# A change to a kernel

A Trainium2 kernel in raw Bass. Each change is traced through the code before it is run; then its result is given, and at the end why.

## The inputs

The reference program's inputs, by name, type and shape:

~~~text
x: float32 [1, 256, 512]
ctx_2048: float32 [1, 4096, 512]
L0_xattn_wq: float32 [512, 2048]
L0_xattn_wk: float32 [512, 512]
L0_xattn_wv: float32 [512, 512]
L0_xattn_wo: float32 [2048, 512]
L0_xattn_wk_ctx: float32 [512, 512]
L0_xattn_wv_ctx: float32 [512, 512]
L0_xattn_q_norm_w: float32 [128]
L0_xattn_k_norm_w: float32 [128]
L0_attn_W_in: float32 [2320, 512]
L0_attn_conv_w: float32 [1280, 4]
L0_attn_conv_b: float32 [1280]
L0_attn_dt_bias: float32 [16]
L0_attn_A_log: float32 [16]
L0_attn_D: float32 [16]
L0_attn_norm_weight: float32 [1024]
L0_attn_W_out: float32 [512, 1024]
L0_ffn_gate_w: float32 [512, 32]
L0_ffn_wg: float32 [32, 512, 192]
L0_ffn_wu: float32 [32, 512, 192]
L0_ffn_wd: float32 [32, 192, 512]
L0_ffn_sg: float32 [512, 384]
L0_ffn_su: float32 [512, 384]
L0_ffn_sd: float32 [384, 512]
~~~

## The kernel

This version passes the check below. Parts that the changes do not touch are left out, as marked.

~~~python
import numpy as np
import concourse.bass as bass
from concourse import mybir
F32 = mybir.dt.float32
F32R = mybir.dt.float32r
ALU = mybir.AluOpType
ACT = mybir.ActivationFunctionType
AX = mybir.AxisListType.X
P = 128
L, DM = 256, 512
TT = L // P
KD = DM // P
TC = 4096
NH, NKV, HD = 16, 4, 128
REP = NH // NKV
TK = TC + L
KTILES = TK // P
CH = 512
SCALE = 1.0 / float(np.sqrt(HD))
BATCH = 256
NBATCH = TC // BATCH
BT = BATCH // P
MASKED = -3.0e38
DI, NS, MH, MP = 1024, 128, 16, 64
DX = DI + 2 * NS
DCONV = 4
NCT = DX // P
DPROJ = 2 * DI + 2 * NS + MH
NE, FE, TOPK, FS = 32, 192, 6, 384
NFS = FS // P
NFT = NFS + NE * FE // P
class Line:
    def __init__(self, nc, ctx, name):
        self.sem = ctx.enter_context(nc.semaphore("done_" + name))
        self.count = 0
        self.steps = []
        self.waited = {}
    def wait(self, *tokens):
        for t in flat(tokens):
            sem, value = t
            if self.waited.get(id(sem), 0) < value:
                self.waited[id(sem)] = value
                self.steps.append(lambda e, s=sem, v=value: e.wait_ge(s, v))
    def put(self, issue, *tokens):
        self.wait(*tokens)
        self.steps.append(issue)
    def do(self, issue, *tokens):
        self.wait(*tokens)
        self.count += 1
        self.steps.append(lambda e: issue(e).then_inc(self.sem, 1))
        return (self.sem, self.count)
    def last(self):
        return (self.sem, self.count) if self.count else None
    def dma(self, out, in_, arrived, *tokens):
        self.wait(*tokens)
        arrived.count += 16
        self.steps.append(lambda e: e.dma_start(out, in_).then_inc(arrived.sem, 16))
        return (arrived.sem, arrived.count)
    def run(self, engine):
        for step in self.steps:
            step(engine)
class Arrival:
    def __init__(self, nc, ctx, name):
        self.sem = ctx.enter_context(nc.semaphore("dma_" + name))
        self.count = 0
def flat(tokens):
    for t in tokens:
        if t is None:
            continue
        if isinstance(t, list):
            yield from flat(t)
        else:
            yield t
class Region:
    def __init__(self, nc, base, size):
        self.nc, self.base, self.size, self.used = nc, base, size, 0
    def take(self, name, shape, dtype=F32, parts=P):
        n = 4 * int(np.prod(shape))
        n = (n + 31) // 32 * 32
        assert self.used + n <= self.size, (name, self.used, n, self.size)
        t = self.nc.alloc_sbuf_tensor_at(name, [parts, *shape], dtype, offset=self.base + self.used)
        self.used += n
        return t
    def again(self):
        return Region(self.nc, self.base, self.size)
def build_program(nc, t):
    from contextlib import ExitStack
    ctx = ExitStack()
    with ctx:
        PE, DVE, ACTE, POOL, SP = (Line(nc, ctx, n) for n in ("pe", "dve", "act", "pool", "sp"))
        def arrival(name):
            return Arrival(nc, ctx, name)
        base = (nc.sbuf_base + 31) // 32 * 32
        sizes = dict(keep=12288, k=34816, v=34816, spare=16096, s01=34816, s23=34816, pt=12288, q=32768)
        region, at = {}, base
# ... lines 96 to 99 left out
        bank = [ctx.enter_context(nc.psum_tensor(f"bank{i}", [P, 512], F32)) for i in range(8)]
        bank_free = [[] for _ in range(8)]
        k_spill = nc.dram_tensor("k_spill", (NKV, 2, HD, TK), F32).ap()
        v_spill = nc.dram_tensor("v_spill", (NKV, 2, P, KTILES, HD), F32).ap()
        keep = region["keep"]
        x_sb = keep.take("x_sb", [TT, DM])
        ident = keep.take("ident", [P])
# ... lines 107 to 109 left out
        power = keep.take("power", [P])
# ... lines 111 to 121 left out
        gate_w = keep.take("gate_w", [KD, NE])
# ... lines 123 to 133 left out
        def layernorm_tile(tt, write_to, ready, eps, x):
            a = DVE.do(lambda e: e.bn_stats(stats[:, tt, :], x[:, tt, :]), ready)
            b = DVE.do(lambda e: e.bn_aggr(moments[:, tt, :], stats[:, tt, :]), a)
            c = DVE.do(lambda e: e.tensor_scalar(shifted[:, tt, :], moments[:, tt, 1:2], eps, None, ALU.add), b)
            d = POOL.do(lambda e: e.tensor_tensor(rstd[:, tt, :], shifted[:, tt, :], power[:, 0:1], ALU.pow), c, consts)
            return DVE.do(lambda e: e.tensor_scalar(write_to[:, tt, :], x[:, tt, :], moments[:, tt, 0:1],
                                                    rstd[:, tt, :], ALU.subtract, ALU.mult), d)
        def transpose_tile(tt, src, ready, copies):
            b = 6 + tt
            PE.wait(ready, consts, bank_free[b])
            for k in range(KD):
                tr = lambda e, k=k: e.transpose(bank[b][:, k * P:(k + 1) * P], src[:, tt, k * P:(k + 1) * P], ident[:, :])
                done = PE.do(tr) if k == KD - 1 else PE.put(tr)
            got = copies(tt, bank[b], done)
            bank_free[b] = [got]
            return got
# ... lines 150 to 165 left out
        NCR = 3
# ... lines 167 to 187 left out
        def load_ctx(b):
            if b < NBATCH:
                ctx_loaded[b] = SP.dma(ctx_raw[b % NCR][:, :, :, :], t["ctx"][:, b * BT:(b + 1) * BT], ctx_in[b % NCR],
                                       ctx_read.get(b - NCR))
# ... lines 192 to 197 left out
        NW = 6
        w_loaded, w_split, w_split_read = {}, {}, {}
        def load_w(c):
            if c < NW:
                w_loaded[c] = SP.dma(w_raw[:, :, :], t["w_qkv"][:, c], w_raw_in, w_split.get(c - 1))
        load_w(0)
        for b in range(1, NCR):
            load_ctx(b)
        def split(dst_hi, dst_lo, src, ready, free=None):
            hi = ACTE.do(lambda e: e.copy(dst_hi, src), ready, free)
            lo = DVE.do(lambda e: e.tensor_tensor(dst_lo, src, dst_hi, ALU.subtract), hi, free)
            return [hi, lo]
        def split_w(c):
            if c < NW:
                z = c % 2
                w_split[c] = split(w_hl[z][:, 0], w_hl[z][:, 1], w_raw[:, :, :], w_loaded[c], w_split_read.get(c - 2))
                load_w(c + 1)
        NT = TC // P
# ... lines 216 to 220 left out
        def split_ctx(i):
            b, s, z = i // BT, i % BT, i % 2
            src = ctx_raw[b % NCR][:, s]
            hi = ACTE.do(lambda e: e.copy(ctx_hl[z][:, 0], src), ctx_loaded[b], hl_free[z])
            lo = POOL.do(lambda e: e.tensor_tensor(ctx_hl[z][:, 1], src, ctx_hl[z][:, 0], ALU.subtract), hi, hl_free[z])
            hl_done[i] = [hi, lo]
            if s == BT - 1:
                ctx_read[b] = [hi, lo]
                load_ctx(b + NCR)
# ... lines 230 to 232 left out
        def to_xnT(tt, src, ready):
            v = src[:, :].rearrange("p (k t) -> p k t", k=KD)
            return split(xnT[:, 0, :, tt * P:(tt + 1) * P], xnT[:, 1, :, tt * P:(tt + 1) * P], v, ready)
        H2 = HD // 2
        def rope_tables():
            for j in range(2):
                w = w_norm[:, j, :]
                for tt in range(TT):
                    POOL.do(lambda e, tt=tt, j=j, w=w: e.tensor_tensor(rope[:, tt, j, 0, :], rope_raw[:, tt, 0, :], w, ALU.mult), sides)
                    for a, b in ((0, H2), (H2, 0)):
                        done = POOL.do(lambda e, tt=tt, j=j, w=w, a=a, b=b: e.tensor_tensor(
                            rope[:, tt, j, 1, a:a + H2], rope_raw[:, tt, 1, a:a + H2], w[:, b:b + H2], ALU.mult), sides)
            return done
        def heads(ap):
            return ap.rearrange("p (h d) -> p h d", h=4)
        def per_head(ap, n=HD):
            return ap.unsqueeze(2).to_broadcast([P, 4, n])
        PROJ, TURN = 6, 7
# ... lines 251 to 253 left out
        NSTEP = NW * TT
        def own_project(n):
            c, tt = n // TT, n % TT
            PE.wait(w_split[c], xnT_done[tt], bank_free[PROJ])
            for k in range(KD):
                for m, (a, w) in enumerate([(0, 0), (0, 1), (1, 0)]):
                    mm = lambda e, a=a, w=w, k=k, m=m: e.matmul(bank[PROJ][:, :], xnT[:, a, k, tt * P:(tt + 1) * P], w_hl[c % 2][:, w, k, :],
                                                                start=k == 0 and m == 0, stop=k == KD - 1 and m == 2)
                    proj = PE.do(mm) if k == KD - 1 and m == 2 else PE.put(mm)
            w_split_read[c] = proj
            return proj
# ... lines 265 to 308 left out
        def spill(b, slot, k_ready, v_ready):
            spilled[b] = [
                SP.dma(k_spill[:, :, :, b * BATCH:(b + 1) * BATCH].rearrange("g l p t -> p g l t"), k_stage[slot][:, :, :, :].bitcast(F32), k_out[slot], k_ready),
                SP.dma(v_spill[:, :, :, b * BT:(b + 1) * BT, :].rearrange("g l p t d -> p g l (t d)"),
                       v_stage[slot][:, :, :, :, :].bitcast(F32).rearrange("p g l t d -> p g l (t d)"), v_out[slot], v_ready)]
            return spilled[b]
        def spill_self():
            b = NBATCH
            spilled[b] = []
            for j in range(2):
                spilled[b].append(SP.dma(k_spill[:, j, :, TC:TK].rearrange("g p t -> p g t"), k_self[j][:, :, :].bitcast(F32), arrival(f"k_self{j}"), self_done[0]))
                spilled[b] += [SP.dma(v_spill[:, j, :, b * BT + tt, :].rearrange("g p d -> p g d"),
                                      v_self[j][:, tt, :].bitcast(F32).rearrange("p (g d) -> p g d", g=NKV), arrival(f"v_self{j}{tt}"), self_done[1]) for tt in range(TT)]
# ... lines 322 to 324 left out
        PIECE = 1024
        NPIECE = -(-TK // PIECE)
# ... lines 327 to 329 left out
        def piece_batches(i):
            return [spilled[b] for b in range(i * PIECE // BATCH, min((i + 1) * PIECE, TK) // BATCH)]
        def load_k(g, i, free):
            lo, hi = i * PIECE, min((i + 1) * PIECE, TK)
            k_here[g, i] = SP.dma(kT[:, :, lo:hi].bitcast(F32), k_spill[g][:, :, lo:hi].rearrange("l p t -> p l t"), k_in[i], free, piece_batches(i))
        def load_v(g, i, free):
            lo, hi = i * PIECE // P, min((i + 1) * PIECE, TK) // P
            v_here[g, i] = SP.dma(vN[:, :, lo:hi, :].bitcast(F32).rearrange("p l t d -> p l (t d)"),
                                  v_spill[g][:, :, lo:hi, :].rearrange("l p t d -> p l (t d)"), v_in[i], free, piece_batches(i))
# ... lines 339 to 384 left out
        FIRST_OWN = 2
# ... lines 386 to 418 left out
        def finish_projections():
            turn(NT - 1)
            load_k(0, NPIECE - 2, stage1_done)
            while early:
                load, p = early.pop(0)
                load(0, p, stage1_done)
            load_v(0, NPIECE - 2, stage1_done)
# ... lines 426 to 428 left out
        NPT = 4
        sp = region["spare"]
        pT = [[reg.take(f"pT_hi{i}", [512], F32R), reg.take(f"pT_lo{i}", [512], F32R)] for i, reg in enumerate([region["pt"]] * 3 + [sp])]
        NCHK = TC // CH + 1
# ... lines 433 to 435 left out
        NEXP = 4
# ... lines 437 to 470 left out
        def exponentials(h, qt):
            r, z = 2 * (h % 2) + qt, h % 2
            expd[h, qt] = []
            m1 = DVE.do(lambda e: e.reduce_max(row_max[r][:, :], chunk_max[r][:, :], AX), maxed[h, qt])
            m2 = DVE.do(lambda e: e.tensor_scalar(neg_max[r][:, :], row_max[r][:, :], -SCALE, None, ALU.mult), m1, s_free[r])
            step = 1024
            def part(i):
                lo, hi = i * step, (i + 1) * step if i < NEXP - 1 else TK
                expd[h, qt].append((hi, ACTE.do(lambda e: e.activation(
                    s_buf[r][:, lo:hi], s_buf[r][:, lo:hi], ACT.Exp, bias=neg_max[r][:, 0:1], scale=SCALE,
                    accum_out=sums[z][:, qt, i:i + 1]), m2, small_free[z])))
            exp_parts.extend(lambda i=i: part(i) for i in range(NEXP))
        def exp_of(h, qt, kt):
            return next(tok for hi, tok in expd[h, qt] if (kt + 1) * P <= hi)
# ... lines 485 to 526 left out
        def invert_sums(h):
            z = h % 2
            r1 = DVE.do(lambda e: e.reduce_sum(den[z][:, :, 0], sums[z][:, :, :], AX), expd[h, 0][-1][1], expd[h, 1][-1][1])
            r2 = DVE.do(lambda e: e.reciprocal(rden[z][:, :, 0], den[z][:, :, 0]), r1, small_free[z])
            r3 = [DVE.do(lambda e, qt=qt: e.tensor_scalar(diag[z][:, qt, :], ident[:, :], rden[z][:, qt, 0:1], None, ALU.mult), r2) for qt in range(2)]
            inverted[h] = r3
        def spread_sums(h):
            z = h % 2
            b = pcount[0] % 3
            pcount[0] += 1
            r3 = inverted[h]
            spread = PE.do(lambda e: e.matmul(bank[b][:, 0:L], ones[:, :], diag[z][:, :, :].rearrange("p a b -> p (a b)"), start=True, stop=True), r3, bank_free[b])
            cp = ACTE.do(lambda e: e.copy(rden_all[z][:, :], bank[b][:, 0:L]), spread)
            bank_free[b] = [cp]
            spread_done[h] = cp
        def finish_head(h):
            z = h % 2
            o = DVE.do(lambda e: e.tensor_tensor(outT[:, h, :], bank[5 + z][:, 0:L], rden_all[z][:, :], ALU.mult), spread_done[h],
                       reads[h, KTILES // 2 - 1], [scored[h, qt, NCHK - 1] for qt in range(2)])
            bank_free[5 + z] = [o]
            small_free[z] = [o]
            return o
        NPAIR = KTILES // 2
        chunks = [(qt, c) for qt in range(2) for c in range(NCHK)]
        out_done = {}
        def score_some(h, todo, count):
            g = h // REP
            for _ in range(min(count, len(todo))):
                qt, c = todo.pop(0)
                score(h, qt, c)
                if c == NCHK - 1:
                    exponentials(h, qt)
                if h % REP == REP - 1 and qt == 1 and g + 1 < NKV:
                    if c % 2 == 1:
                        load_k(g + 1, c // 2, [scored[h, 1, c], scored[h, 0, c]])
                    elif c == NCHK - 1:
                        load_k(g + 1, c // 2, [scored[h, 1, c], scored[h, 0, c]])
# ... lines 564 to 571 left out
        LAG = 2
        INVERT_AT, SPREAD_AT = 6, 12
        behind = []
        def oldest():
            h, kk, products = behind.pop(0)
            products()
            g = h // REP
            if h % REP == REP - 1 and g + 1 < NKV and (kk % 4 == 3 or kk == NPAIR - 1):
                load_v(g + 1, kk // 4, reads[h, kk])
            if kk == NPAIR - 1:
                out_done[h] = finish_head(h)
# ... lines 583 to 627 left out
        def to_uT(tt, src, ready):
            return ACTE.do(lambda e: e.copy(uT[:, :, tt * P:(tt + 1) * P], src[:, :].rearrange("p (k t) -> p k t", k=KD)), ready, attention_over)
        for tt in range(TT):
# ... lines 631 to 641 left out
        PAD = DCONV - 1
# ... lines 643 to 658 left out
        cs = keep.take("cs", [TT, MH])
        ecs = keep.take("ecs", [MH])
        dec0 = keep.take("dec0", [MH])
# ... lines 662 to 664 left out
        NRAW, NHL = 5, 4
# ... lines 666 to 671 left out
        def load_e(j):
            if j < NFT:
                e_here[j] = SP.dma(e_raw[j % NRAW][:, :, :], t["experts"][j], e_in[j % NRAW], e_read.get(j - NRAW, wo_read))
# ... lines 675 to 682 left out
        z_bank = {0: 3, 1: 4}
        def project_z(tt, c):
            b = z_bank[c]
            PE.wait(uT_done[tt], w_in_here[2], bank_free[b])
            for k in range(KD):
                mm = lambda e, k=k: e.matmul(bank[b][:, :], uT[:, k, tt * P:(tt + 1) * P], w_z[:, k, c * 512:(c + 1) * 512],
                                             start=k == 0, stop=k == KD - 1)
                done = PE.do(mm) if k == KD - 1 else PE.put(mm)
            return done
        def gate_z(tt, c, ready):
            b = z_bank[c]
            got = ACTE.do(lambda e: e.activation(gate[:, tt, c * 512:(c + 1) * 512], bank[b][:, :], ACT.Silu), ready, attention_over)
            bank_free[b] = [got]
            gate_done.append(got)
# ... lines 697 to 700 left out
        for tt in range(TT):
# ... lines 702 to 709 left out
        bank_free[5] = [k1]
# ... lines 711 to 714 left out
        chain = {"at": k3}
        def step(issue, *more):
            def go():
                chain["at"] = DVE.do(issue, chain["at"], *more)
            return go
# ... lines 720 to 732 left out
        conv_free = [[] for _ in range(4)]
        def project_pair(n, lo, steps_of_dt):
            b = n % 3
            PE.wait(uT_done, w_in_here[0] if lo >= 8 else w_in_here[1], bank_free[b])
            for i in range(2):
                ct = lo + i
                for k in range(KD):
                    w = w_xb[:, k, (ct - 8) * P:(ct - 7) * P] if ct >= 8 else w_xa[:, k, ct * P:(ct + 1) * P]
                    mm = lambda e, i=i, w=w, k=k: e.matmul(bank[b][:, i * L:(i + 1) * L], w, uT[:, k, :], start=k == 0, stop=k == KD - 1)
                    done = PE.do(mm) if k == KD - 1 and i == 1 else PE.put(mm)
            cp = ACTE.do(lambda e: e.copy(x_pad[:, lo:lo + 2, PAD:], bank[b][:, :].rearrange("p (c t) -> p c t", c=2)), done, attention_over)
            bank_free[b] = [cp]
            tok = {}
            for j in range(DCONV):
                for ct in (lo, lo + 1):
                    z = 2 * (n % 2) + ct % 2
                    if j == 0:
                        tok[ct] = DVE.do(lambda e, ct=ct, z=z: e.tensor_scalar(conv_acc[z][:, :], x_pad[:, ct, 0:L], conv_w[:, ct, 0:1], None, ALU.mult),
                                         cp, pads, small, conv_free[z], attention_over)
                    else:
                        tok[ct] = DVE.do(lambda e, ct=ct, z=z, j=j: e.scalar_tensor_tensor(
                            out=conv_acc[z][:, :], in0=x_pad[:, ct, j:j + L], scalar=conv_w[:, ct, j:j + 1], in1=conv_acc[z][:, :],
                            op0=ALU.mult, op1=ALU.add), tok[ct])
                for _ in range(steps_of_dt):
                    if dt_chain:
                        dt_chain.pop(0)()
            for ct in (lo, lo + 1):
                z = 2 * (n % 2) + ct % 2
                xc_done[ct] = ACTE.do(lambda e, ct=ct, z=z: e.activation(xc[:, ct, :], conv_acc[z][:, :], ACT.Silu, bias=conv_b[:, ct:ct + 1]), tok[ct], attention_over)
                conv_free[z] = [xc_done[ct]]
            return done
        project_pair(0, 8, 1)
        project_pair(1, 0, 1)
        gate_z(1, 0, project_z(1, 0))
        project_pair(2, 2, 2)
        while dt_chain:
            dt_chain.pop(0)()
        dA_done = dt_done = chain["at"]
        gate_z(1, 1, project_z(1, 1))
        PE.wait(dA_done, bank_free[5])
        PE.put(lambda e: e.matmul(bank[5][:, 0:TT * MH], upto[:, :], dA.rearrange("p t h -> p (t h)"), start=True, stop=True))
        cs_mm = PE.do(lambda e: e.matmul(bank[5][:, 64:64 + MH], ones[:, :], dtb[8][:, 0, :], start=True, stop=True))
        cs_cp = DVE.do(lambda e: e.tensor_copy(cs[:, :, :].rearrange("p t h -> p (t h)"), bank[5][:, 0:TT * MH]), cs_mm)
        d0 = DVE.do(lambda e: e.tensor_tensor(dec0[:, :], bank[5][:, 64:64 + MH], cs[:, 0, :], ALU.subtract), cs_cp)
        bank_free[5] = [d0]
        project_pair(3, 4, 0)
        in_read = project_pair(4, 6, 0)
        turn_of = [0]
        def next_bank():
            turn_of[0] += 1
            return (turn_of[0] - 1) % 8
        gq = {}
        for tt in range(TT):
            span = slice(tt * P, (tt + 1) * P)
            b = next_bank()
            gm = PE.do(lambda e, span=span, b=b: e.matmul(bank[b][:, 0:P], xc[:, 8, span], xc[:, 9, span], start=True, stop=True),
                       xc_done[8], xc_done[9], bank_free[b])
            gq[tt] = DVE.do(lambda e, tt=tt, b=b: e.tensor_tensor(g_m[tt][:, :], bank[b][:, 0:P], upto[:, :], ALU.mult), gm)
            bank_free[b] = [gq[tt]]
        b = next_bank()
        bt = PE.do(lambda e, b=b: e.transpose(bank[b][:, 0:P], xc[:, 8, 0:P], ident[:, :]), bank_free[b])
        bn = ACTE.do(lambda e, b=b: e.copy(b_nat[:, :], bank[b][:, 0:P]), bt)
        bank_free[b] = [bn]
        d1 = ACTE.do(lambda e: e.activation(dec0[:, :], dec0[:, :], ACT.Exp), d0)
        ecs_done = ACTE.do(lambda e: e.activation(ecs[:, :], cs[:, 1, :], ACT.Exp), cs_cp)
        x_ready, xd_done, dec_done, yt = {}, {}, {}, {}
        def x_rows(tt, c):
            span = slice(tt * P, (tt + 1) * P)
            b = next_bank()
            PE.wait([xc_done[ct] for ct in range(4 * c, 4 * c + 4)], bank_free[b])
            for i in range(4):
                tr = lambda e, i=i: e.transpose(bank[b][:, i * P:(i + 1) * P], xc[:, 4 * c + i, span], ident[:, :])
                tp = PE.do(tr) if i == 3 else PE.put(tr)
            hh = slice(8 * c, 8 * c + 8)
            src = bank[b][:, :].rearrange("p (h d) -> p h d", h=8)
            a1 = DVE.do(lambda e: e.tensor_tensor(xdt[tt][:, hh, :], src, dtb[7][:, tt, hh].unsqueeze(2).to_broadcast([P, 8, MP]), ALU.mult),
                        tp, dt_done, attention_over)
            a2 = DVE.do(lambda e: e.tensor_tensor(
                xD[:, tt, c * 512:(c + 1) * 512].rearrange("p (h d) -> p h d", h=8), src, d_all[:, hh].unsqueeze(2).to_broadcast([P, 8, MP]), ALU.mult),
                small, in_read)
            bank_free[b] = [a2]
            x_ready[tt, c], xd_done[tt, c] = a1, a2
        def decay_rows(tt, c):
            out = []
            for q in range(2):
                b = next_bank()
                PE.wait(dA_done, bank_free[b])
                h0 = 8 * c + 4 * q
                for i in range(4):
                    mm = lambda e, i=i, h0=h0, b=b: e.matmul(bank[b][:, i * P:(i + 1) * P], dtb[8][:, tt, h0 + i:h0 + i + 1].to_broadcast([P, P]), upto[:, :],
                                                             start=True, stop=True)
                    done = PE.do(mm) if i == 3 else PE.put(mm)
                for i in range(4):
                    row, src, own = decays[tt][:, h0 + i, :], bank[b][:, i * P:(i + 1) * P], cs[:, tt, h0 + i:h0 + i + 1]
                    if q == 0:
                        got = DVE.do(lambda e, row=row, src=src, own=own: e.tensor_scalar(row, src, own, 0.0, ALU.subtract, ALU.min), done, cs_cp, attention_over)
                    else:
                        got = ACTE.do(lambda e, row=row, src=src, own=own: e.activation(row, src, ACT.Relu, bias=own, scale=-1.0), done, cs_cp, attention_over)
                bank_free[b] = [got]
                rows = decays[tt][:, h0:h0 + 4, :]
                out.append(ACTE.do(lambda e, q=q, rows=rows: e.activation(rows, rows, ACT.Exp, scale=1.0 if q == 0 else -1.0), got))
            return out
        def mask_rows(tt, c, ready):
            hh = slice(8 * c, 8 * c + 8)
            dec_done[tt, c] = DVE.do(lambda e: e.tensor_tensor(decays[tt][:, hh, :], decays[tt][:, hh, :],
                                                               g_m[tt][:, :].unsqueeze(1).to_broadcast([P, 8, P]), ALU.mult), ready, gq[tt])
        def y_rows(tt, c):
            b = next_bank()
            PE.wait(dec_done[tt, c], x_ready[tt, c], bank_free[b])
            for i in range(8):
                h = 8 * c + i
                mm = lambda e, i=i, h=h: e.matmul(bank[b][:, i * MP:(i + 1) * MP], decays[tt][:, h, :], xdt[tt][:, h, :], start=True, stop=True)
                done = PE.do(mm) if i == 7 else PE.put(mm)
            cc = slice(c * 512, (c + 1) * 512)
            a = DVE.do(lambda e: e.tensor_tensor(y[:, tt, cc], bank[b][:, :], xD[:, tt, cc], ALU.add), done, xd_done[tt, c], uT_done)
            bank_free[b] = [a]
            yt[tt, c] = DVE.do(lambda e: e.tensor_tensor(y[:, tt, cc], y[:, tt, cc], gate[:, tt, cc], ALU.mult), a, gate_done)
        x_rows(0, 0)
        e00 = decay_rows(0, 0)
        x_rows(0, 1)
        xs = []
        for c in range(2):
            hh = slice(8 * c, 8 * c + 8)
            xs.append(DVE.do(lambda e, hh=hh, c=c: e.tensor_tensor(xds[:, c * 512:(c + 1) * 512].rearrange("p (h d) -> p h d", h=8), xdt[0][:, hh, :],
                                                                   dec0[:, hh].unsqueeze(2).to_broadcast([P, 8, MP]), ALU.mult),
                             x_ready[0, c], d1, wo_read))
        e01 = decay_rows(0, 1)
        mask_rows(0, 0, e00)
        st_done = []
        for c in range(2):
            b = next_bank()
            sm = PE.do(lambda e, b=b, c=c: e.matmul(bank[b][:, :], b_nat[:, :], xds[:, c * 512:(c + 1) * 512], start=True, stop=True), bn, xs[c], bank_free[b])
            st = ACTE.do(lambda e, b=b, c=c: e.copy(state[:, c * 512:(c + 1) * 512], bank[b][:, :]), sm, attention_over)
            bank_free[b] = [st]
            st_done.append(st)
        y_rows(0, 0)
        x_rows(1, 0)
        mask_rows(0, 1, e01)
        y_rows(0, 1)
        e10 = decay_rows(1, 0)
        x_rows(1, 1)
        for c in range(2):
            b = next_bank()
            cc, hh = slice(c * 512, (c + 1) * 512), slice(8 * c, 8 * c + 8)
            ym = PE.do(lambda e, b=b, cc=cc: e.matmul(bank[b][:, :], xc[:, 9, P:2 * P], state[:, cc], start=True, stop=True), st_done[c], bank_free[b])
            src = bank[b][:, :].rearrange("p (h d) -> p h d", h=8)
            off = DVE.do(lambda e, cc=cc, hh=hh, src=src: e.tensor_tensor(xds[:, cc].rearrange("p (h d) -> p h d", h=8), src,
                                                                         ecs[:, hh].unsqueeze(2).to_broadcast([P, 8, MP]), ALU.mult), ym, ecs_done)
            bank_free[b] = [off]
            xd_done[1, c] = POOL.do(lambda e, cc=cc: e.tensor_tensor(xD[:, 1, cc], xD[:, 1, cc], xds[:, cc], ALU.add), off, xd_done[1, c])
        e11 = decay_rows(1, 1)
        junk = Region(nc, m23.base, 4096).take("junk", [DI])
        yT = Region(nc, m23.base + 4096, 8192).take("yT", [DI // P, L])
        ysum = keep.take("ysum", [TT, 1])
        yrs = keep.take("yrs", [TT, 1])
        rs_done, yT_done, x2_done = {}, {}, {}
        def turn_y(tt):
            sq = ACTE.do(lambda e: e.activation(junk[:, :], y[:, tt, :], ACT.Square, accum_out=ysum[:, tt, :]), yt[tt, 0], yt[tt, 1], in_read, ACTE.last())
            s2 = DVE.do(lambda e: e.tensor_scalar(ysum[:, tt, :], ysum[:, tt, :], 1.0 / DI, 1e-5, ALU.mult, ALU.add), sq)
            rs_done[tt] = POOL.do(lambda e: e.tensor_tensor(yrs[:, tt, :], ysum[:, tt, :], power[:, 0:1], ALU.pow), s2)
            for c in range(2):
                b = next_bank()
                PE.wait(yt[tt, c], bank_free[b])
                for i in range(4):
                    tr = lambda e, c=c, i=i, b=b: e.transpose(bank[b][:, i * P:(i + 1) * P], y[:, tt, (4 * c + i) * P:(4 * c + i + 1) * P], ident[:, :])
                    tp = PE.do(tr) if i == 3 else PE.put(tr)
                got = DVE.do(lambda e, c=c, b=b: e.tensor_copy(
                    yT[:, 4 * c:4 * c + 4, tt * P:(tt + 1) * P], bank[b][:, :].rearrange("p (k t) -> p k t", k=4)), tp, list(xc_done.values()))
                bank_free[b] = [got]
                yT_done[tt, c] = got
        def project_y(tt, between=None):
            b = next_bank()
            PE.wait(w_out_ready, bank_free[b])
            for k in range(DI // P):
                if between and k == 4:
                    between()
                if k % 4 == 0:
                    PE.wait(yT_done[tt, k // 4])
                mm = lambda e, k=k: e.matmul(bank[b][:, :], yT[:, k, tt * P:(tt + 1) * P], w_out[:, k, :], start=k == 0, stop=k == DI // P - 1)
                done = PE.do(mm) if k == DI // P - 1 else PE.put(mm)
            x2_done[tt] = DVE.do(lambda e: e.scalar_tensor_tensor(out=x_sb[:, tt, :], in0=bank[b][:, :], scalar=yrs[:, tt, :], in1=x_sb[:, tt, :],
                                                                  op0=ALU.mult, op1=ALU.add), done, rs_done[tt], un_done)
            bank_free[b] = [x2_done[tt]]
        turn_y(0)
        mask_rows(1, 0, e10)
        y_rows(1, 0)
        mask_rows(1, 1, e11)
        project_y(0)
        y_rows(1, 1)
        turn_y(1)
        over_xc = Region(nc, m23.base + 14464, 10240)
        fn = over_xc.take("fn", [TT, DM])
        fT = over_xc.take("fT", [KD, L])
        over_gate = Region(nc, m23.base + 24704, 8192)
        fT_hl = [over_gate.take("fT_hi", [KD, L], F32R), over_gate.take("fT_lo", [KD, L], F32R)]
        over_yT = Region(nc, m23.base, 8192)
        flat_c = [over_yT.take(f"flat_c{i}", [4 * L], parts=1) for i in range(2)]
        fv = region["v"].again()
        comb = fv.take("comb", [NE, L])
        fp = region["pt"].again()
        hid = [[fp.take(f"hid{i}_{j}", [L]) for j in range(2)] for i in range(2)]
        act_hl = [[fp.take(f"act{i}_{j}", [L], F32R) for j in range(2)] for i in range(3)]
        fs = Region(nc, region["spare"].base, region["spare"].size)
        scores_x = fs.take("scores_x", [TT, NE + 2])
        replaced = fs.take("replaced", [TT, NE + 2])
        top = fs.take("top", [TT, 8])
        cw = fs.take("cw", [TT, NE])
        csum = fs.take("csum", [TT, 1])
        crec = fs.take("crec", [TT, 1])
        cT = fs.take("cT", [L], parts=NE)
        split_done, fT_done, fn_done = [], [], []
        xc_over = [PE.last()]
        def to_fT(tt, src, ready):
            v = src[:, :].rearrange("p (k t) -> p k t", k=KD)
            sl = slice(tt * P, (tt + 1) * P)
            hi = ACTE.do(lambda e: e.copy(fT_hl[0][:, :, sl], v), ready, list(yt.values()))
            lo = DVE.do(lambda e: e.tensor_tensor(fT_hl[1][:, :, sl], v, fT_hl[0][:, :, sl], ALU.subtract), hi)
            a = DVE.do(lambda e: e.tensor_copy(fT[:, :, sl], v), ready, xc_over)
            split_done.extend([hi, lo])
            return [a, hi, lo]
        def split_e(j):
            src, dst = e_raw[j % NRAW], e_hl[j % NHL]
            free = hl_read.get(j - NHL, [wo_read if j < 2 else in_read])
            hi = ACTE.do(lambda e: e.copy(dst[:, 0], src[:, :, :]), e_here[j], free)
            lo = DVE.do(lambda e: e.tensor_tensor(dst[:, 1], src[:, :, :], dst[:, 0], ALU.subtract), hi, free)
            e_split[j] = [hi, lo]
            e_read[j] = [hi, lo]
            load_e(j + NRAW)
        fn_done.append(layernorm_tile(0, fn, [x2_done[0], xc_over], 1e-5, x_sb))
        split_e(0)
        split_e(1)
        project_y(1, lambda: fT_done.append(transpose_tile(0, fn, fn_done[0], to_fT)))
        mamba_done = [PE.last(), DVE.last(), ACTE.last(), POOL.last()]
        fn_done.append(layernorm_tile(1, fn, [x2_done[1], xc_over], 1e-5, x_sb))
        fT_done.append(transpose_tile(1, fn, fn_done[1], to_fT))
        def up(j):
            b = j % 3
            w = e_hl[j % NHL]
            PE.wait(e_split[j], split_done, bank_free[b])
            for m in range(2):
                for k in range(KD):
                    for n, (a, x) in enumerate([(0, 0), (0, 1), (1, 0)]):
                        mm = lambda e, m=m, k=k, a=a, x=x, n=n: e.matmul(
                            bank[b][:, m * L:(m + 1) * L], w[:, a, m, k * P:(k + 1) * P], fT_hl[x][:, k, :],
                            start=k == 0 and n == 0, stop=k == KD - 1 and n == 2)
                        done = PE.do(mm) if m == 1 and k == KD - 1 and n == 2 else PE.put(mm)
            return done
        act_free = [[], [], []]
        hid_free = [[], []]
        act_done = {}
        def activate(j, ready, comb_ready):
            b, z = j % 3, j % 2
            ah, al = act_hl[j % 3]
            sg, pr = hid[z]
            g = ACTE.do(lambda e: e.activation(sg[:, :], bank[b][:, 0:L], ACT.Silu), ready, hid_free[z], mamba_done)
            if j >= NFS:
                f0 = (j - NFS) * P
                parts = []
                for p0 in (0, H2):
                    parts.append((f0 + p0) // FE)
                if parts[0] == parts[1]:
                    g = POOL.do(lambda e: e.tensor_tensor(sg[:, :], sg[:, :], comb[:, parts[0], :], ALU.mult), g, comb_ready[parts[0]])
                else:
                    for p0, ex_ in zip((0, H2), parts):
                        g = POOL.do(lambda e, p0=p0, ex_=ex_: e.tensor_tensor(sg[p0:p0 + H2, :], sg[p0:p0 + H2, :], comb[p0:p0 + H2, ex_, :], ALU.mult),
                                    g, comb_ready[ex_])
            a = DVE.do(lambda e: e.tensor_tensor(pr[:, :], sg[:, :], bank[b][:, L:2 * L], ALU.mult), g, hid_free[z], mamba_done)
            bank_free[b] = [a]
            hi = ACTE.do(lambda e: e.copy(ah[:, :], pr[:, :]), a, act_free[j % 3])
            lo = POOL.do(lambda e: e.tensor_tensor(al[:, :], pr[:, :], ah[:, :], ALU.subtract), hi, act_free[j % 3])
            hid_free[z] = [hi, lo]
            act_done[j] = [hi, lo]
        def down(j):
            w = e_hl[j % NHL]
            PE.wait(act_done[j])
            if j == 0:
                PE.wait(bank_free[4], bank_free[5])
            for tt in range(TT):
                for n, (a, d) in enumerate([(0, 0), (0, 1), (1, 0)]):
                    mm = lambda e, tt=tt, a=a, d=d, n=n: e.matmul(bank[4 + tt][:, :], act_hl[j % 3][a][:, tt * P:(tt + 1) * P], w[:, d, 2, :],
                                                                  start=j == 0 and n == 0, stop=j == NFT - 1 and n == 2)
                    done = PE.do(mm) if n == 2 and tt == TT - 1 else PE.put(mm)
            act_free[j % 3] = [done]
            hl_read[j] = [done]
            return done
        PE.wait(fT_done, gate_w_here, bank_free[3])
        for tt in range(TT):
            for k in range(KD):
                mm = lambda e, tt=tt, k=k: e.matmul(bank[3][:, tt * NE:(tt + 1) * NE], fT[:, k, tt * P:(tt + 1) * P], gate_w[:, k, :], start=k == 0, stop=k == KD - 1)
                lg = PE.do(mm) if k == KD - 1 and tt == TT - 1 else PE.put(mm)
        sg_ = ACTE.do(lambda e: e.activation(scores_x[:, :, 0:NE], bank[3][:, 0:TT * NE].rearrange("p (t e) -> p t e", t=TT), ACT.Sigmoid), lg, mamba_done)
        sent = [POOL.do(lambda e, i=i: e.memset(scores_x[:, :, NE + i:NE + i + 1], -1.0 - i), mamba_done) for i in range(2)]
        for tt in range(TT):
            r1 = DVE.do(lambda e, tt=tt: e.max(top[:, tt, :], scores_x[:, tt, :]), sg_, sent, mamba_done)
            r1 = DVE.do(lambda e, tt=tt: e.tensor_copy(top[:, tt, TOPK:8], scores_x[:, tt, NE:NE + 2]), r1)
            r2 = DVE.do(lambda e, tt=tt: e.match_replace(replaced[:, tt, :], top[:, tt, :], scores_x[:, tt, :], -4.0), r1)
            r3 = DVE.do(lambda e, tt=tt: e.tensor_scalar(replaced[:, tt, 0:NE], replaced[:, tt, 0:NE], -3.0, None, ALU.is_lt), r2)
            r4 = DVE.do(lambda e, tt=tt: e.tensor_tensor(cw[:, tt, :], replaced[:, tt, 0:NE], scores_x[:, tt, 0:NE], ALU.mult), r3)
            r5 = DVE.do(lambda e, tt=tt: e.reduce_sum(csum[:, tt, :], cw[:, tt, :], AX), r4)
            r6 = DVE.do(lambda e, tt=tt: e.tensor_scalar(csum[:, tt, :], csum[:, tt, :], 1e-20, None, ALU.add), r5)
            r7 = DVE.do(lambda e, tt=tt: e.reciprocal(crec[:, tt, :], csum[:, tt, :]), r6)
            r8 = DVE.do(lambda e, tt=tt: e.tensor_scalar(cw[:, tt, :], cw[:, tt, :], crec[:, tt, :], None, ALU.mult), r7)
            ct_ = PE.do(lambda e, tt=tt: e.transpose(bank[6][0:NE, tt * P:(tt + 1) * P], cw[:, tt, :], ident[:, :]), r8, bank_free[6])
        bank_free[3] = [sg_]
        ctc = DVE.do(lambda e: e.tensor_copy(cT[:, :], bank[6][0:NE, 0:L]), ct_)
        bank_free[6] = [ctc]
        comb_ready, fc_free = {}, [[mamba_done], [mamba_done]]
        fc_in = [arrival(f"flat{i}") for i in range(2)]
        for q in range(NE // 4):
            z = q % 2
            row = SP.dma(flat_c[z][0:1, :].rearrange("o (e t) -> o e t", e=4), cT[4 * q:4 * q + 4, :], fc_in[z], ctc, fc_free[z])
            pbk = POOL.do(lambda e, q=q, z=z: e.partition_broadcast(comb[:, 4 * q:4 * q + 4, :].rearrange("p e t -> p (e t)"), flat_c[z][0:1, :]), row, mamba_done)
            fc_free[z] = [pbk]
            for e_ in range(4 * q, 4 * q + 4):
                comb_ready[e_] = pbk
        split_e(2)
        for j in range(NFT):
            if j >= 1 and j + 2 < NFT:
                split_e(j + 2)
            done = up(j)
            activate(j, done, comb_ready)
            if j >= 1:
                last = down(j - 1)
        last = down(NFT - 1)
        outs = []
        o_sb = fn
        for tt in range(TT):
            o = DVE.do(lambda e, tt=tt: e.tensor_tensor(o_sb[:, tt, :], x_sb[:, tt, :], bank[4 + tt][:, :], ALU.add), last, fT_done)
            outs.append(SP.dma(t["out"][:, tt], o_sb[:, tt, :], arrival(f"out{tt}"), o))
        SP.wait(outs, *spilled.values())
        block = ctx.enter_context(nc.Block())
        @block.tensor
        def _(e):
            PE.run(e)
        @block.vector
        def _(e):
            DVE.run(e)
        @block.scalar
        def _(e):
            ACTE.run(e)
        @block.gpsimd
        def _(e):
            POOL.run(e)
        @block.sync
        def _(e):
            SP.run(e)
def laid_out(i):
    def tiles(w):
        return w.reshape(-1, P, w.shape[-1]).transpose(1, 0, 2)
# ... lines 1082 to 1096 left out
    a["gate_w"] = tiles(i["L0_ffn_gate_w"])
    def hidden(shared, experts):
        w = np.concatenate([shared[:, :], experts.transpose(1, 0, 2).reshape(DM, NE * FE)], 1)
        return w.reshape(KD, P, NFT, P).transpose(2, 1, 0, 3).reshape(NFT, P, 512)
# ... lines 1101 to 1108 left out
def kernel(**inputs):
# ... lines 1110 to 1114 left out
    for name, a in laid_out({k: np.asarray(v) for k, v in inputs.items()}).items():
        arrays[f"in_{name}"] = a
        tensors[name] = nc.dram_tensor(f"in_{name}", a.shape, _mybir.dt.from_np(a.dtype), kind="ExternalInput").ap()
    tensors["out"] = nc.dram_tensor("out_x", (P, TT, DM), F32, kind="ExternalOutput").ap()
# ... lines 1119 to 1123 left out
~~~

## The check

Each version is built for the chip and then run in the instruction-level simulator with its race detector on. The run must end, and the outputs must be finite and agree with the reference within bounds. A version can fail by a data race, a semaphore race, a deadlock, NaN or inf, wrong values, a read of memory that it has not written, or a refusal by the build. The simulator fills memory that was never written with NaN and refuses most reads of bytes that still belong to an earlier tile. The race detector takes semaphore waits and drains, with what follows from them, as order. Queue order serves between TensorE's matmuls and transposes, except in the row-tile case below; on another engine it does not order a compute instruction's write after an earlier compute instruction's read, whatever the distance. It also counts as data races, when nothing orders them, two engines on one PSUM bank and 32-partition quadrant, reads included; two matmuls from different row tiles of one tiling mode into one bank and quadrant; and two Pool instructions in which different Q7 cores both read or both write the same 16 partitions, the cores being counted from each operand's start partition. A wait on an engine's compute instruction covers its earlier compute instructions. Most reads of SBUF or PSUM bytes last written under another tensor's name are refused, padding included.

## Change 1, to the kernel above

~~~diff
--- before.py
+++ after.py
@@ -763,24 +763,23 @@
             return done
         project_pair(0, 8, 1)
         project_pair(1, 0, 1)
-        gate_z(1, 0, project_z(1, 0))
         project_pair(2, 2, 2)
         while dt_chain:
             dt_chain.pop(0)()
         dA_done = dt_done = chain["at"]
-        gate_z(1, 1, project_z(1, 1))
+        project_pair(3, 4, 0)
         PE.wait(dA_done, bank_free[5])
         PE.put(lambda e: e.matmul(bank[5][:, 0:TT * MH], upto[:, :], dA.rearrange("p t h -> p (t h)"), start=True, stop=True))
         cs_mm = PE.do(lambda e: e.matmul(bank[5][:, 64:64 + MH], ones[:, :], dtb[8][:, 0, :], start=True, stop=True))
         cs_cp = DVE.do(lambda e: e.tensor_copy(cs[:, :, :].rearrange("p t h -> p (t h)"), bank[5][:, 0:TT * MH]), cs_mm)
         d0 = DVE.do(lambda e: e.tensor_tensor(dec0[:, :], bank[5][:, 64:64 + MH], cs[:, 0, :], ALU.subtract), cs_cp)
         bank_free[5] = [d0]
-        project_pair(3, 4, 0)
-        in_read = project_pair(4, 6, 0)
+        in_read_xa = project_pair(4, 6, 0)
+        gate_z(1, 0, project_z(1, 0))
         turn_of = [0]
         def next_bank():
             turn_of[0] += 1
-            return (turn_of[0] - 1) % 8
+            return (6, 7, 0, 2, 5, 1, 3, 4)[(turn_of[0] - 1) % 8]
         gq = {}
         for tt in range(TT):
             span = slice(tt * P, (tt + 1) * P)
@@ -793,8 +792,6 @@
         bt = PE.do(lambda e, b=b: e.transpose(bank[b][:, 0:P], xc[:, 8, 0:P], ident[:, :]), bank_free[b])
         bn = ACTE.do(lambda e, b=b: e.copy(b_nat[:, :], bank[b][:, 0:P]), bt)
         bank_free[b] = [bn]
-        d1 = ACTE.do(lambda e: e.activation(dec0[:, :], dec0[:, :], ACT.Exp), d0)
-        ecs_done = ACTE.do(lambda e: e.activation(ecs[:, :], cs[:, 1, :], ACT.Exp), cs_cp)
         x_ready, xd_done, dec_done, yt = {}, {}, {}, {}
         def x_rows(tt, c):
             span = slice(tt * P, (tt + 1) * P)
@@ -809,7 +806,7 @@
                         tp, dt_done, attention_over)
             a2 = DVE.do(lambda e: e.tensor_tensor(
                 xD[:, tt, c * 512:(c + 1) * 512].rearrange("p (h d) -> p h d", h=8), src, d_all[:, hh].unsqueeze(2).to_broadcast([P, 8, MP]), ALU.mult),
-                small, in_read)
+                small, in_read_xa)
             bank_free[b] = [a2]
             x_ready[tt, c], xd_done[tt, c] = a1, a2
         def decay_rows(tt, c):
@@ -848,8 +845,13 @@
             bank_free[b] = [a]
             yt[tt, c] = DVE.do(lambda e: e.tensor_tensor(y[:, tt, cc], y[:, tt, cc], gate[:, tt, cc], ALU.mult), a, gate_done)
         x_rows(0, 0)
+        z11 = project_z(1, 1)
+        in_read = [in_read_xa, z11]
+        gate_z(1, 1, z11)
+        d1 = ACTE.do(lambda e: e.activation(dec0[:, :], dec0[:, :], ACT.Exp), d0)
+        ecs_done = ACTE.do(lambda e: e.activation(ecs[:, :], cs[:, 1, :], ACT.Exp), cs_cp)
+        x_rows(0, 1)
         e00 = decay_rows(0, 0)
-        x_rows(0, 1)
         xs = []
         for c in range(2):
             hh = slice(8 * c, 8 * c + 8)
@@ -858,6 +860,7 @@
                              x_ready[0, c], d1, wo_read))
         e01 = decay_rows(0, 1)
         mask_rows(0, 0, e00)
+        x_rows(1, 0)
         st_done = []
         for c in range(2):
             b = next_bank()
@@ -865,12 +868,12 @@
             st = ACTE.do(lambda e, b=b, c=c: e.copy(state[:, c * 512:(c + 1) * 512], bank[b][:, :]), sm, attention_over)
             bank_free[b] = [st]
             st_done.append(st)
+        e10 = decay_rows(1, 0)
+        mask_rows(0, 1, e01)
         y_rows(0, 0)
-        x_rows(1, 0)
-        mask_rows(0, 1, e01)
+        x_rows(1, 1)
         y_rows(0, 1)
-        e10 = decay_rows(1, 0)
-        x_rows(1, 1)
+        e11 = decay_rows(1, 1)
         for c in range(2):
             b = next_bank()
             cc, hh = slice(c * 512, (c + 1) * 512), slice(8 * c, 8 * c + 8)
@@ -880,16 +883,12 @@
                                                                          ecs[:, hh].unsqueeze(2).to_broadcast([P, 8, MP]), ALU.mult), ym, ecs_done)
             bank_free[b] = [off]
             xd_done[1, c] = POOL.do(lambda e, cc=cc: e.tensor_tensor(xD[:, 1, cc], xD[:, 1, cc], xds[:, cc], ALU.add), off, xd_done[1, c])
-        e11 = decay_rows(1, 1)
         junk = Region(nc, m23.base, 4096).take("junk", [DI])
         yT = Region(nc, m23.base + 4096, 8192).take("yT", [DI // P, L])
         ysum = keep.take("ysum", [TT, 1])
         yrs = keep.take("yrs", [TT, 1])
         rs_done, yT_done, x2_done = {}, {}, {}
         def turn_y(tt):
-            sq = ACTE.do(lambda e: e.activation(junk[:, :], y[:, tt, :], ACT.Square, accum_out=ysum[:, tt, :]), yt[tt, 0], yt[tt, 1], in_read, ACTE.last())
-            s2 = DVE.do(lambda e: e.tensor_scalar(ysum[:, tt, :], ysum[:, tt, :], 1.0 / DI, 1e-5, ALU.mult, ALU.add), sq)
-            rs_done[tt] = POOL.do(lambda e: e.tensor_tensor(yrs[:, tt, :], ysum[:, tt, :], power[:, 0:1], ALU.pow), s2)
             for c in range(2):
                 b = next_bank()
                 PE.wait(yt[tt, c], bank_free[b])
@@ -900,6 +899,10 @@
                     yT[:, 4 * c:4 * c + 4, tt * P:(tt + 1) * P], bank[b][:, :].rearrange("p (k t) -> p k t", k=4)), tp, list(xc_done.values()))
                 bank_free[b] = [got]
                 yT_done[tt, c] = got
+        def scale_of_y(tt):
+            sq = ACTE.do(lambda e: e.activation(junk[:, :], y[:, tt, :], ACT.Square, accum_out=ysum[:, tt, :]), yt[tt, 0], yt[tt, 1], in_read, ACTE.last())
+            s2 = DVE.do(lambda e: e.tensor_scalar(ysum[:, tt, :], ysum[:, tt, :], 1.0 / DI, 1e-5, ALU.mult, ALU.add), sq)
+            rs_done[tt] = POOL.do(lambda e: e.tensor_tensor(yrs[:, tt, :], ysum[:, tt, :], power[:, 0:1], ALU.pow), s2)
         def project_y(tt, between=None):
             b = next_bank()
             PE.wait(w_out_ready, bank_free[b])
@@ -915,11 +918,13 @@
             bank_free[b] = [x2_done[tt]]
         turn_y(0)
         mask_rows(1, 0, e10)
+        mask_rows(1, 1, e11)
+        scale_of_y(0)
+        project_y(0)
         y_rows(1, 0)
-        mask_rows(1, 1, e11)
-        project_y(0)
         y_rows(1, 1)
         turn_y(1)
+        scale_of_y(1)
         over_xc = Region(nc, m23.base + 14464, 10240)
         fn = over_xc.take("fn", [TT, DM])
         fT = over_xc.take("fT", [KD, L])
@@ -958,13 +963,21 @@
             e_split[j] = [hi, lo]
             e_read[j] = [hi, lo]
             load_e(j + NRAW)
+        def route_logits(tt):
+            PE.wait(fT_done[tt], gate_w_here, bank_free[3])
+            for k in range(KD):
+                mm = lambda e, k=k: e.matmul(bank[3][:, tt * NE:(tt + 1) * NE], fT[:, k, tt * P:(tt + 1) * P], gate_w[:, k, :], start=k == 0, stop=k == KD - 1)
+                done = PE.do(mm) if k == KD - 1 else PE.put(mm)
+            return done
         fn_done.append(layernorm_tile(0, fn, [x2_done[0], xc_over], 1e-5, x_sb))
         split_e(0)
         split_e(1)
         project_y(1, lambda: fT_done.append(transpose_tile(0, fn, fn_done[0], to_fT)))
+        route_logits(0)
         mamba_done = [PE.last(), DVE.last(), ACTE.last(), POOL.last()]
         fn_done.append(layernorm_tile(1, fn, [x2_done[1], xc_over], 1e-5, x_sb))
         fT_done.append(transpose_tile(1, fn, fn_done[1], to_fT))
+        lg = route_logits(1)
         def up(j):
             b = j % 3
             w = e_hl[j % NHL]
@@ -999,7 +1012,7 @@
             a = DVE.do(lambda e: e.tensor_tensor(pr[:, :], sg[:, :], bank[b][:, L:2 * L], ALU.mult), g, hid_free[z], mamba_done)
             bank_free[b] = [a]
             hi = ACTE.do(lambda e: e.copy(ah[:, :], pr[:, :]), a, act_free[j % 3])
-            lo = POOL.do(lambda e: e.tensor_tensor(al[:, :], pr[:, :], ah[:, :], ALU.subtract), hi, act_free[j % 3])
+            lo = DVE.do(lambda e: e.tensor_tensor(al[:, :], pr[:, :], ah[:, :], ALU.subtract), hi, act_free[j % 3])
             hid_free[z] = [hi, lo]
             act_done[j] = [hi, lo]
         def down(j):
@@ -1015,33 +1028,27 @@
             act_free[j % 3] = [done]
             hl_read[j] = [done]
             return done
-        PE.wait(fT_done, gate_w_here, bank_free[3])
-        for tt in range(TT):
-            for k in range(KD):
-                mm = lambda e, tt=tt, k=k: e.matmul(bank[3][:, tt * NE:(tt + 1) * NE], fT[:, k, tt * P:(tt + 1) * P], gate_w[:, k, :], start=k == 0, stop=k == KD - 1)
-                lg = PE.do(mm) if k == KD - 1 and tt == TT - 1 else PE.put(mm)
         sg_ = ACTE.do(lambda e: e.activation(scores_x[:, :, 0:NE], bank[3][:, 0:TT * NE].rearrange("p (t e) -> p t e", t=TT), ACT.Sigmoid), lg, mamba_done)
+        bank_free[3] = [sg_]
         sent = [POOL.do(lambda e, i=i: e.memset(scores_x[:, :, NE + i:NE + i + 1], -1.0 - i), mamba_done) for i in range(2)]
-        for tt in range(TT):
-            r1 = DVE.do(lambda e, tt=tt: e.max(top[:, tt, :], scores_x[:, tt, :]), sg_, sent, mamba_done)
-            r1 = DVE.do(lambda e, tt=tt: e.tensor_copy(top[:, tt, TOPK:8], scores_x[:, tt, NE:NE + 2]), r1)
-            r2 = DVE.do(lambda e, tt=tt: e.match_replace(replaced[:, tt, :], top[:, tt, :], scores_x[:, tt, :], -4.0), r1)
-            r3 = DVE.do(lambda e, tt=tt: e.tensor_scalar(replaced[:, tt, 0:NE], replaced[:, tt, 0:NE], -3.0, None, ALU.is_lt), r2)
-            r4 = DVE.do(lambda e, tt=tt: e.tensor_tensor(cw[:, tt, :], replaced[:, tt, 0:NE], scores_x[:, tt, 0:NE], ALU.mult), r3)
-            r5 = DVE.do(lambda e, tt=tt: e.reduce_sum(csum[:, tt, :], cw[:, tt, :], AX), r4)
-            r6 = DVE.do(lambda e, tt=tt: e.tensor_scalar(csum[:, tt, :], csum[:, tt, :], 1e-20, None, ALU.add), r5)
-            r7 = DVE.do(lambda e, tt=tt: e.reciprocal(crec[:, tt, :], csum[:, tt, :]), r6)
-            r8 = DVE.do(lambda e, tt=tt: e.tensor_scalar(cw[:, tt, :], cw[:, tt, :], crec[:, tt, :], None, ALU.mult), r7)
-            ct_ = PE.do(lambda e, tt=tt: e.transpose(bank[6][0:NE, tt * P:(tt + 1) * P], cw[:, tt, :], ident[:, :]), r8, bank_free[6])
-        bank_free[3] = [sg_]
-        ctc = DVE.do(lambda e: e.tensor_copy(cT[:, :], bank[6][0:NE, 0:L]), ct_)
-        bank_free[6] = [ctc]
+        at = {tt: [sg_, sent, mamba_done] for tt in range(TT)}
+        for issue in (lambda e, tt: e.max(top[:, tt, :], scores_x[:, tt, :]),
+                      lambda e, tt: e.tensor_copy(top[:, tt, TOPK:8], scores_x[:, tt, NE:NE + 2]),
+                      lambda e, tt: e.match_replace(replaced[:, tt, :], top[:, tt, :], scores_x[:, tt, :], -4.0),
+                      lambda e, tt: e.tensor_scalar(replaced[:, tt, 0:NE], replaced[:, tt, 0:NE], -3.0, None, ALU.is_lt),
+                      lambda e, tt: e.tensor_tensor(cw[:, tt, :], replaced[:, tt, 0:NE], scores_x[:, tt, 0:NE], ALU.mult),
+                      lambda e, tt: e.reduce_sum(csum[:, tt, :], cw[:, tt, :], AX),
+                      lambda e, tt: e.tensor_scalar(csum[:, tt, :], csum[:, tt, :], 1e-20, None, ALU.add),
+                      lambda e, tt: e.reciprocal(crec[:, tt, :], csum[:, tt, :]),
+                      lambda e, tt: e.tensor_scalar(cw[:, tt, :], cw[:, tt, :], crec[:, tt, :], None, ALU.mult)):
+            for tt in range(TT):
+                at[tt] = DVE.do(lambda e, tt=tt, issue=issue: issue(e, tt), at[tt])
         comb_ready, fc_free = {}, [[mamba_done], [mamba_done]]
         fc_in = [arrival(f"flat{i}") for i in range(2)]
-        for q in range(NE // 4):
+        def spread_weights(q):
             z = q % 2
             row = SP.dma(flat_c[z][0:1, :].rearrange("o (e t) -> o e t", e=4), cT[4 * q:4 * q + 4, :], fc_in[z], ctc, fc_free[z])
-            pbk = POOL.do(lambda e, q=q, z=z: e.partition_broadcast(comb[:, 4 * q:4 * q + 4, :].rearrange("p e t -> p (e t)"), flat_c[z][0:1, :]), row, mamba_done)
+            pbk = POOL.do(lambda e: e.partition_broadcast(comb[:, 4 * q:4 * q + 4, :].rearrange("p e t -> p (e t)"), flat_c[z][0:1, :]), row, mamba_done)
             fc_free[z] = [pbk]
             for e_ in range(4 * q, 4 * q + 4):
                 comb_ready[e_] = pbk
@@ -1051,6 +1058,14 @@
                 split_e(j + 2)
             done = up(j)
             activate(j, done, comb_ready)
+            if j == 0:
+                for tt in range(TT):
+                    ct_ = PE.do(lambda e, tt=tt: e.transpose(bank[6][0:NE, tt * P:(tt + 1) * P], cw[:, tt, :], ident[:, :]), at[tt], bank_free[6])
+                ctc = DVE.do(lambda e: e.tensor_copy(cT[:, :], bank[6][0:NE, 0:L]), ct_)
+                bank_free[6] = [ctc]
+                spread_weights(0)
+            elif j < NE // 4:
+                spread_weights(j)
             if j >= 1:
                 last = down(j - 1)
         last = down(NFT - 1)
~~~

### Trace

1. Hunks in order.
- `gate_z(1,0)` moves after `project_pair(4,6,0)`. `project_pair(3,4,0)` moves before the cumsum matmuls into bank 5. `in_read` becomes `in_read_xa`.
- `next_bank` follows (6,7,0,2,5,1,3,4).
- `d1` and `ecs_done` move later on ACT.
- `a2` (writes `xD`) waits on `in_read_xa`.
- `project_z(1,1)` and `gate_z(1,1)` (bank 4, reads `w_z`) move after `x_rows(0,0)`. `in_read = [in_read_xa, z11]`.
- `x_rows`, `decay_rows`, `mask_rows` and `y_rows` are reordered.
- `scale_of_y` is split from `turn_y`.
- `route_logits(tt)` is new, on bank 3.
- `lo` in `activate` moves from POOL to DVE and writes F32R `al`.
- The top-k chain is interleaved over tt.
- The bank 6 transposes, `ctc` and `spread_weights` move into the expert loop.

2. Banks handed out in the new order:
- gq 6, 7; bt 0; x_rows(0,0) 2; x_rows(0,1) 5.
- decay(0,0) 1, 3; decay(0,1) 4, 6; x_rows(1,0) 7; state 0, 2.
- decay(1,0) 5, 1; y(0,0) 3; x_rows(1,1) 4; y(0,1) 6; decay(1,1) 7, 0; ym 2, 5.
- turn_y(0) 1, 3; project_y(0) 4; y(1,0) 6; y(1,1) 7; turn_y(1) 0, 2; project_y(1) 5.

Every PE writer waits on `bank_free[b]`, and every user resets it. Banks 3 and 4 reach decay(0,0) and decay(0,1) holding the gate_z tokens `got`.

3. Does `project_y(1)` collide with `transpose_tile(0)`? That tile uses `b = 6 + tt` = 6, while the open group sits in bank 5. `project_y(1)` sets `bank_free[5] = [x2_done[1]]`, and `down(0)` waits on `bank_free[4], bank_free[5]`. Bank 4 holds `x2_done[0]`. Both accumulator banks are released before their first `start`.

4. Bank 3 for `route_logits`. Its last user is turn_y(0) c=1, token `got`, and `PE.wait(fT_done[tt], gate_w_here, bank_free[3])` covers it. `fT_done[0]` exists because `between()` ran at k=4. tt=0 writes columns 0:32 and closes its group. tt=1 writes 32:64 with `start`. The Trainium skill's page "PSUM — Partial Sum Buffer" states that such a matmul clears bits, not data, so the first 32 columns survive. `sg_` reads after `lg`, the last matmul, and matmuls complete in program order.

5. Does `a2` of `x_rows(0,0)` overwrite weights that `project_z(1,1)` reads later?
- Before the change, `in_read` was the last matmul of `project_pair(4,6,0)`, which reads `w_xa`, and it also followed all `w_z` reads.
- Now `xD[:,0,0:512]` is written with only `in_read_xa` awaited, and the `w_z[:,k,512:1024]` reads are issued afterwards.
- The placement of `xD`, `w_xa` and `w_z` is in lines that are left out.
- `xdt` waits on `tp`, `dt_done` and `attention_over`, not on `in_read`.
- The printed lines separate the tokens: `junk` and `split_e` (j = 2 and 3) still wait on the full `in_read`.
- All later `a2` follow a transpose issued after `z11`: `a1` waits on `tp`, which covers it. The exposure is limited to 2 KiB per partition of `xD`, and no printed line places `w_z` there.

6. `gate_done`. `gate_z(1,0)` and `gate_z(1,1)` both append before the first `y_rows` flattens the list. `project_z(1,0)` waits on `bank_free[3]` from the earlier use. `yT` waits on all `xc_done`. `yT` copies also follow PE transposes issued after `z11`.

7. `dec0`. `d1` waits on `d0`, and `xs` waits on `d1`, defined before use. `off` waits on `ecs_done`. `decay_rows` reads `dtb[8]` and `cs` after `dA_done` and `cs_cp`. `project_pair(3,4,0)` uses bank 0 after pair 0's `cp`. Its `conv_acc[2,3]` wait on `conv_free`, as before.

8. `xds` reuse. The state matmuls `sm` read `xds`, and `off` rewrites it after `ym`. `ym` waits on `st_done[c]`, which waited on `sm`. The POOL add waits on `off` and `xd_done[1,c]`. x_rows(1,0) and x_rows(1,1) both come before that loop, so the tokens exist. `y_rows(1,c)` picks up the replaced POOL token.

9. Two engines on one bank in `decay_rows`: q=0 is read by DVE only, q=1 by ACT only, in separate banks. `mask_rows` waits on both Exp tokens. `y_rows(0,0)` follows `mask_rows(0,0)`, `y_rows(0,1)` follows `mask_rows(0,1)`, and `y_rows(1,*)` follow both masks. All dictionary keys are set before they are read.

10. `scale_of_y`. The Square waits on `yt`, `in_read` and `ACTE.last()`, which orders the two writes of `junk`. ACT and PE both only read `y` in SBUF. `rs_done[0]` is set before `project_y(0)` and `rs_done[1]` before `project_y(1)`. `flat_c` lies over `junk` and half of `yT` and waits on `mamba_done`. That list is taken after `route_logits(0)`, so it covers `project_y(1)`'s matmuls and the Square.

11. Overlays.
- `fn` and `fT` lie over `xc` and wait on `xc_over = [PE.last()]`, taken after `turn_y(1)`, which is after `ym`, the last `xc` read.
- `fT_hl` lies over `gate`. `hi` waits on all four `yt`.
- `fn[:,1]` is written after `x2_done[1]`.

12. `lo` on DVE. `split_e` and `to_fT` show DVE writing F32R SBUF with the same subtract, and all operands here are SBUF at partition 0. It waits on `hi`, which waited on `a`, and on `act_free`. The next write of `pr` waits on `hid_free[z] = [hi, lo]`, an explicit semaphore wait on the same engine. The next write of `sg` waits on `hi`, which covers `a`'s read.

13. Top-k. Each `at[tt]` waits on its predecessor, and the two tiles use disjoint slices. The lambdas bind `tt` and `issue` by default.

14. Bank 6 at j=0. `bank_free[6]` is `[[a, hi, lo]]` from `to_fT(0)`, and `flat` recurses into lists. `ctc` waits on the second transpose. `ctc` is assigned in the enclosing function before `spread_weights(0)` reads it. `q` is a parameter of each call, so the lambda binds correctly.

15. Is `comb_ready[e]` present when `activate(j)` needs it? After trip j, `spread_weights(0..j)` have run, and `activate(j)` sees experts up to 4j−1.
- j=3: f0=0, expert 0.
- j=4: 128 and 192 give experts 0 and 1.
- j=8: 640 and 704 give expert 3.
- j=50: 6016 and 6080 give expert 31, spread at j=7.

NFT = 3+48 = 51, so no key is missing.

16. Deadlock. Every token is created before the step that waits on it, so each wait points backwards in one global order, and no cycle forms. Semaphores: `fc_in[z]` takes q=0,2,4,6 at 16, 32, 48, 64. Each DMA waits on `fc_free[z]`, the broadcast that waited on the previous DMA, so one transfer is in flight per semaphore. `e_in` is guarded by `e_read` as before.

17. POOL neighbours. `partition_broadcast` now interleaves with the `sg *= comb` multiplies.
- Multiply at trip j reads `comb[:,e]` after waiting on `comb_ready[e]`. The next broadcast writes other columns, 4q:4q+4.
- At j=4 the half multiply on partitions 64:128 counts its cores from 64, and it writes `sg` and reads `comb[64:128,1]`.
- The neighbouring broadcast writes `comb[:,16:20]` and reads `flat_c`.
- By the rule on different cores writing the same 16 partitions, `sg[64:80]` (core 0) and `comb[64:80]` (core 4) both lie on partitions 64 to 79.
- Broadcast 4 waits on `row`, which waits on broadcast 2, issued before that multiply. No wait joins the two.
- The bytes differ, though: separate tensors. In the old order the full-width multiply of trip 5 wrote `sg[1]` on those partitions after waiting only on `g`. `g` there waited on `hid_free[1]` from trip 3, so it was equally unjoined to trip 4's half multiply, and the check accepted that pair.
- The detector therefore tolerated partition sharing on distinct bytes. One difference remains: the POOL `lo` of trip 4, which followed `a`, then stood between them without a POOL self-wait.

18. Weighing. No printed line yields a certain fault. Two risks stay open: the early `xD` write against `w_z` (step 5, placement unseen) and the Pool core rule (step 17). The riskiest new access is `a2` in `x_rows(0,0)`, closed by `small, in_read_xa` provided `xD` overlays `w_xa` alone. The version is expected to pass, with a data race the likeliest failure otherwise.

Verdict before the run: it passes the check (chance of passing: 62 in 100).

### Result

The version failed with a data race.

~~~text
RaceCondition: Serialization hazard (Pool instruction with Q7 core 0 writing SBUF partitions 64-79 then Pool instruction with Q7 core 4 writing SBUF partitions 64-79): the earlier instruction is Pool instruction #141 and engine Pool is only synchronized with Pool instructions through #140 when the current instruction issues; two Q7 cores both reading, or both writing, the same 16 SBUF partitions at the same time can corrupt data and hang the Pool engine (seen on trn2 hardware). Make the Pool engine wait for the earlier instruction's completion before it issues the current one.
Earlier instruction:
I-12480 :  PL TensorTensor wait:S[done_pool]>=131 out=[dt.float32@hid0_0_206_set+16384:[[256, 64], [1, 256]]] in=[dt.float32@hid0_0_206_set+16384:[[256, 64], [1, 256]], dt.float32@comb_205_set+524544:[[8192, 64], [1, 256]]] op=AluOpType.mult  update:S[done_pool]++1
Current instruction:
I-12482 :  PL PartitionBroadcast wait:S[dma_flat0]>=48 out=[dt.float32@comb_205_set+4096:[[8192, 128], [1, 1024]]] in=[dt.float32@flat_c0_203_set:[[1024, 1], [1, 1024]]] isa_opcode=240 verify=True op_name=PartitionBroadcast _channels=128  update:S[done_pool]++1
~~~

## Trying a fix

Step 17 located this pair: #141 is trip 4's `sg[64:128]` multiply, core 0; the PartitionBroadcast writing `comb` at +4096 (q=4), core 4, follows, synchronized only through #140. Moving `lo` to DVE removed the join; distinct bytes are no excuse. Trip 7 repeats it. `spread_weights` must wait on `POOL.last()`.

~~~diff
--- before.py
+++ after.py
@@ -1049,5 +1049,5 @@
             z = q % 2
             row = SP.dma(flat_c[z][0:1, :].rearrange("o (e t) -> o e t", e=4), cT[4 * q:4 * q + 4, :], fc_in[z], ctc, fc_free[z])
-            pbk = POOL.do(lambda e: e.partition_broadcast(comb[:, 4 * q:4 * q + 4, :].rearrange("p e t -> p (e t)"), flat_c[z][0:1, :]), row, mamba_done)
+            pbk = POOL.do(lambda e: e.partition_broadcast(comb[:, 4 * q:4 * q + 4, :].rearrange("p e t -> p (e t)"), flat_c[z][0:1, :]), row, mamba_done, POOL.last())
             fc_free[z] = [pbk]
             for e_ in range(4 * q, 4 * q + 4):
~~~

Each broadcast now waits for the Pool instruction before it, so trips 4 and 7 are both ordered. From trip 10 on, the next multiply waits on its Silu, which follows the previous `hi` on ACT, and that waited on `a` and so on the half multiply. The new wait points backwards, so it brings no deadlock and no space. Left-out placement of `xD` and faults in later trips remain the risk. Chance of passing: 85 in 100.

The patched version passed the check.

The run confirms that the added wait closes the reported pair and that the check finds no further fault behind it; the patched version was not run on a chip. The patch cures the fault. It also orders broadcasts that follow full-width Pool work, where the cores already agree, so the cores give up running ahead there. Waiting on the half multiply's token at trips 4 and 7 alone, or returning `lo` to Pool, would also serve; neither was run.

## Why change 1 failed

The check's rule asks for a wait between two Pool instructions in which different Q7 cores both read or both write the same 16 partitions, and exempts no separate tensors. Before the change all broadcasts came before the expert loop, and the Pool `lo` waited on `hi`, `a` and `g`, the half multiply. The Trainium skill's "GPSIMD Engine Reference" agrees that consecutive Pool instructions do not order the cores. The chip was not run.

The trace in hindsight. Step 17 found the exact pair and wrote "No wait joins the two", then dismissed it: "The detector therefore tolerated partition sharing on distinct bytes." The printed rule speaks of partitions and makes no exception for separate tensors.

The dismissal assumed that in the old order trip 5's multiply was "equally unjoined to trip 4's half multiply". That is false. `lo` had no direct wait on a Pool token, but the chain of waits from `lo` back to `g` was not followed. The check counts what follows from waits, so Pool was ordered behind that multiply before it issued anything after `lo`. Trip 5's multiply also waits on its Silu, which follows trip 4's `hi` on ACT and so leads back to the half multiply. Step 12 checked the moved `lo` for its operands and data order, not for the order it had given Pool.

Step 18's "No printed line yields a certain fault" is therefore false. Step 5's `xD` write stands unchanged in the patched version and did not fail the check.

To carry over. When a change moves an instruction off Pool or inserts one there, compare the start partitions of the operands of each Pool instruction with those of the Pool instructions after it. Where different cores both read or both write the same 16 partitions, follow the waits that Pool has made by the time it issues the later one until they cover the earlier one's token. Separate tensors do not close the check's rule on cores sharing 16 partitions.
